# A change to a kernel

A Trainium2 kernel in raw Bass. Each change is traced through the code before it is run; then its result is given, and at the end why.

## The inputs

From the reference program:

~~~python
kernel_name = 'mk_adaln_d1_jaxref_r4_93bb07'
~~~

The reference program's inputs, by name, type and shape:

~~~text
L0_attn_x: float32 [4, 1024, 256]
L0_attn_Wq: float32 [256, 256]
L0_attn_Wk: float32 [256, 256]
L0_attn_Wv: float32 [256, 256]
L0_attn_Wo: float32 [256, 256]
L0_ffn_gate_w: float32 [16, 256]
L0_ffn_w_gate: float32 [16, 256, 128]
L0_ffn_w_up: float32 [16, 256, 128]
L0_ffn_w_down: float32 [16, 128, 256]
L0_ffn_ws_gate: float32 [256, 128]
L0_ffn_ws_up: float32 [256, 128]
L0_ffn_ws_down: float32 [128, 256]
L0_c: float32 [4, 256]
L0_wmod: float32 [256, 1536]
~~~

## The kernel

This version passes the check below. Parts that the changes do not touch are left out, as marked.

~~~python
from contextlib import ExitStack
import concourse.bass as bass
from concourse import mybir
ALU = mybir.AluOpType
ACT = mybir.ActivationFunctionType
AX = mybir.AxisListType
F32 = mybir.dt.float32
BF16 = mybir.dt.bfloat16
I32 = mybir.dt.int32
U32 = mybir.dt.uint32
ds = bass.ds
SP, PE = mybir.EngineType.SP, mybir.EngineType.PE
P = 128
MASKED = -1e30
# ... lines 15 to 21 stand in the diff
    NE, _, M = w_gate.shape
    H, SINKS, WINDOW = 16, 4, 128
    DH = D // H
    SCALE = DH ** -0.5
    TOPK, ROUTE_SCALE = 2, 2.5
    C = D // P
    CH = H // C
    HG = H // 4
    TPB = T // P
    TILES = B * TPB
    GROUP = 4
    GPB = TPB // GROUP
    CAP = B * T // P + 1
# ... lines 35 to 47 stand in the diff
        def sb(name, shape, dt=F32):
            return ctx.enter_context(nc.sbuf_tensor(name, shape, dt))
        def sem(name):
            return ctx.enter_context(nc.semaphore(name))
        slots = nc.dram_tensor("slots", (ROWS, DX), F32, kind="Internal").ap()
        ys = nc.dram_tensor("ys", (TOPK * B * T + NPAD * P, D), F32, kind="Internal").ap()
        mod_rows_out = nc.dram_tensor("mod_rows_out", (B, 4 * D), F32, kind="Internal").ap()
        bank = [ctx.enter_context(nc.psum_tensor(f"bank{i}", [P, 512], F32)) for i in range(8)]
        ident = sb("ident", [P, P])
        ident_b = sb("ident_b", [P, P], BF16)
        before_b = sb("before_b", [P, P], BF16)
        ones_b = sb("ones_b", [P, P], BF16)
# ... lines 60 to 65 left out
        expert_row = sb("expert_row", [P, NE])
# ... lines 67 to 71 left out
        h_flat = h_sb[:].rearrange("p j d -> p (j d)")
# ... lines 73 to 85 left out
        w_gu = sb("w_gu", [P, NE * C * 2 * M])
# ... lines 87 to 92 left out
        wmod_flat = wmod_sb[:].rearrange("p c n -> p (c n)")
        kt_bd = wmod_flat[:, 0:H * P].rearrange("p (c i n) -> p c i n", c=C, i=CH)
        mod_col = sb("mod_col", [P, 2 * C * B])
        GA, SB_, CB, GB = range(4)
# ... lines 97 to 104 left out
        xs = sb("xs", [P, TILES * D])
# ... lines 106 to 146 left out
        sg = sb("sg", [P, UNROLL, M])
        act_sb = sb("act_sb", [P, UNROLL, M])
        act_t = sb("act_t", [P, UNROLL, P])
        logit = sb("logit", [P, TPB, NE])
        top_v = sb("top_v", [P, TPB, 8])
        top_i = sb("top_i", [P, TPB, 8], U32)
        top_if = sb("top_if", [P, GROUP, TOPK])
# ... lines 154 to 160 stand in the diff
        slot_i = sb("slot_i", [P, TOPK, TPB], I32)
        val_all = sb("val_all", [P, TOPK, TILES])
        e_neg = sb("e_neg", [P, TOPK * TILES])
# ... lines 164 to 183 stand in the diff
        xt = p_flat[:, 0:UNROLL * DX].rearrange("p (k d) -> p k d", d=DX)
# ... lines 185 to 194 stand in the diff
        col_ready mod_out mod_in sm_gate_ps sm_gate_sb
        sm_veps sm_rs sm_xnr sm_chain sm_hr sm_proj sm_vps sm_kqr sm_vr sm_log sm_sub sm_exp sm_ptp sm_ptr
        sm_ops sm_or sm_otp sm_otr sm_out sm_done
        at_ch at_xn at_xnt at_h at_q at_k at_v at_qs at_ks at_vs at_log at_sub
        at_exp at_pt at_pts at_o at_on at_ot at_ots at_out at_x
# ... lines 200 to 216 stand in the diff
            return mod_bc[:, ds(b * (4 * D) + kind * D, n * D)]
        class Chain:
            def __init__(self, eng, s, i=0, per=0, at=0):
                self.eng, self.s, self.i, self.per, self.n = eng, s, i, per, at
            def done(self, ins, alone=False):
                ins.then_inc(self.s, 1)
                self.n += 1
                wait = wait_apart if alone else type(self.eng).wait_ge
                wait(self.eng, self.s, self.i * self.per + self.n)
        def wait_apart(eng, s, value):
            eng.wait_ge(s, value)
            if not isinstance(value, int):
                eng.sem_inc(S["waited_apart"], 1)
        def pad_rows(j):
            return pads[:, 2 * j:2 * j + DX]
        def pad_experts(eng, engine, first):
            rows = nc.values_load_multi_w_load_instructions(
                misc[0:1, first:first + NE // 2], (engine,), min_val=0, max_val=ROWS - P,
                skip_runtime_bounds_check_because="a count of at most all tokens, on its expert's first row")[1]
# ... lines 236 to 242 stand in the diff
            return nc.values_load_multi_w_load_instructions(
                tab[0:1, ds(first, n)], (engine,), min_val=0, max_val=top,
                skip_runtime_bounds_check_because="the experts' numbers and tiles are clamped where the table is made")[1]
        block = ctx.enter_context(nc.Block())
        @block.sync
        def _(sp):
# ... lines 249 to 259 left out
            for b in range(B):
                dst = xs[:, b * TPB * D:(b + 1) * TPB * D].rearrange("p (j d) -> p j d", d=D)
                sp.dma_start(dst, x[b].rearrange("(j p) d -> p j d", p=P)).then_inc(ld_x[b], 16)
                if b == 0:
                    sp.dma_start(w_route[:, :, NE:NE + M], chunks(ws_gate)).then_inc(S["ld_ws"], 16)
                    sp.dma_start(w_route[:, :, NE + M:NR], chunks(ws_up)).then_inc(S["ld_ws"], 16)
# ... lines 266 to 269 left out
            for b in range(B):
                sp.dma_start(mod_bc[:, b * 4 * D:(b + 1) * 4 * D],
                             mod_rows_out[b:b + 1, :].to_broadcast([P, 4 * D])).then_inc(S["mod_in"], 16)
            sp.wait_ge(S["sm_done"], 1)
            for b in range(B):
                sp.wait_ge(ld_x[b], 16)
# ... lines 276 to 278 left out
            gu = w_gu[:].rearrange("p (c e m) -> p e c m", c=C, m=2 * M)
            for n, w in enumerate((w_gate, w_up)):
                for c in range(C):
                    sp.dma_start(gu[:, :, c, n * M:(n + 1) * M],
# ... lines 283 to 285 left out
            sp.wait_ge(S["const"], N_CONST)
            for s in range(SPARE):
                r = (NE * CAP + s) * P
                sp.dma_start(slots[r:r + P, :], pad_rows(NE + s)).then_inc(S["pad_dmas"], 16)
            sp.wait_ge(S["tables"], 1)
            pad_experts(sp, SP, 0)
            sp.wait_ge(S["tables"], 2)
            last4, fours = tile_count(sp)
            sp.wait_ge(S["pad_dmas"], 16 * (SPARE + NE))
            for s in scattered:
# ... lines 296 to 301 stand in the diff
                    rows = table(SP, TABLE + t, UNROLL, ROWS - P)
                if n > 0:
# ... lines 304 to 309 stand in the diff
                for k in range(UNROLL):
                    wait_apart(sp, ex_tr_ps[k], n)
                    wait_apart(sp, row_ready[k], n)
                    load(rows[k], k)
# ... lines 314 to 342 stand in the diff
            c.done(pool.memset(ident[:], 0.0))
            c.done(pool.affine_select(out=ident[:], in_=ident[:], pattern=[[-1, P]], compare_op=ALU.not_equal,
                                        fill=1.0, base=0, channel_multiplier=1))
            c.done(pool.memset(minus_half[:], -0.5))
            c.done(pool.memset(head_block[:], 1.0))
            c.done(pool.affine_select(out=head_block[:], in_=head_block[:], pattern=[[-SINKS, H]],
                                      compare_op=ALU.is_ge, fill=0.0, base=0, channel_multiplier=1))
            c.done(pool.affine_select(out=head_block[:], in_=head_block[:], pattern=[[SINKS, H]],
                                      compare_op=ALU.is_ge, fill=0.0, base=SINKS - 1, channel_multiplier=-1))
            c.done(pool.memset(own_rows[:], 1.0))
            c.done(pool.affine_select(out=own_rows[:], in_=own_rows[:], pattern=[[-DH, CH]],
                                      compare_op=ALU.is_ge, fill=0.0, base=0, channel_multiplier=1))
            c.done(pool.affine_select(out=own_rows[:], in_=own_rows[:], pattern=[[DH, CH]],
                                      compare_op=ALU.is_ge, fill=0.0, base=DH - 1, channel_multiplier=-1))
            c.done(pool.tensor_copy(ident_b[:], ident[:]))
            c.done(pool.memset(small_mask_b[:], 0.0))
            c.done(pool.affine_select(out=small_mask_b[:], in_=small_mask_b[:],
                                      pattern=[[-SINKS, B], [0, H], [-1, SINKS]], compare_op=ALU.is_ge,
                                      fill=MASKED, base=0, channel_multiplier=1))
            c.done(pool.affine_select(out=small_mask_b[:], in_=small_mask_b[:],
                                      pattern=[[SINKS, B], [0, H], [0, SINKS]], compare_op=ALU.is_ge,
# ... lines 364 to 368 left out
            c.done(pool.affine_select(out=causal_b[:], in_=causal_b[:], pattern=[[-1, P]], compare_op=ALU.is_ge,
                                      fill=MASKED, base=0, channel_multiplier=1))
            c.done(pool.memset(pick_rows[:], 0.0))
            c.done(pool.affine_select(out=pick_rows[:], in_=pick_rows[:], pattern=[[-1, B], [0, SINKS]],
                                      compare_op=ALU.not_equal, fill=1.0, base=0, channel_multiplier=1))
            c.done(pool.memset(before_b[:], 0.0))
            c.done(pool.affine_select(out=before_b[:], in_=before_b[:], pattern=[[-1, P]], compare_op=ALU.is_ge,
                                      fill=1.0, base=0, channel_multiplier=1))
            c.done(pool.memset(ones_b[:], 1.0))
            c.done(pool.memset(v_aug[:], 1.0))
            c.done(pool.memset(counted_b[:], 0.0))
            c.done(pool.memset(pads[:, 0:D], 0.0))
            c.done(pool.memset(pads[:, D:], -1.0))
            c.done(pool.iota(token2[:], pattern=[[2 * P, TILES]], base=0, channel_multiplier=2,
                             allow_small_or_imprecise_dtypes=True))
            c.done(pool.iota(pads[:, D::2], pattern=[[P, NPAD]], base=TOPK * B * T - 1, channel_multiplier=1,
                             allow_small_or_imprecise_dtypes=True))
            c.done(pool.memset(ones_row[:], 1.0))
            c.done(pool.iota(expert_no[:], pattern=[[1, NE]], base=0, channel_multiplier=0,
# ... lines 388 to 397 stand in the diff
                pool.tensor_tensor(rstd[:, r], veps[:, r], minus_half[:, r], ALU.pow).then_inc(S["ln_rstd"], 1)
            def scatter(j):
                for k in range(TOPK):
# ... lines 401 to 411 left out
            for b in range(B):
                rsqrt(b, 1, NORMED[1])
                if b > 0:
                    pool.wait_ge(S["slots_ready"], b * GPB)
# ... lines 416 to 418 left out
                pool.tensor_tensor(wsd_gated[:], wsd_sb[:], mbc(b, GB), ALU.mult).then_inc(S["wsd_ready"], 1)
                if b > 0:
                    scatter(GROUP + 2)
                    scatter(GROUP + 3)
# ... lines 423 to 425 left out
                pool.wait_ge(S["slots_ready"], b * GPB + 1)
# ... lines 427 to 430 left out
            pool.wait_ge(S["slots_ready"], B * GPB)
            for j in range(GROUP, TPB):
                scatter(j)
            pool.wait_ge(S["tables"], 2)
            last4, fours = tile_count(pool)
# ... lines 436 to 453 stand in the diff
            act.dma_start(wmod_sb[:], w_mod.rearrange("(c p) n -> p c n", p=P)).then_inc(S["ld_wmod"], 16)
            for b in range(B):
                act.dma_start(sm_q[b * SINKS:(b + 1) * SINKS, :], x[b, T - P - SINKS:T - P, :])\
# ... lines 457 to 464 left out
            act.activation(sm_p[:], sm_p[:], ACT.Exp, scale=SCALE).then_inc(S["sm_exp"], 1)
# ... lines 466 to 469 left out
            act.wait_ge(S["const"], N_CONST)
# ... lines 471 to 480 left out
            def at_exp(b, g):
                act.wait_ge(S["at_sub"], b * (HG + 1) + g + 1)
                if g == HG:
                    act.activation(p_sink[:], p_sink[:], ACT.Exp, scale=SCALE).then_inc(S["at_exp"], 1)
# ... lines 485 to 497 left out
            def second_keys(b, heads):
                for i in heads:
                    last = act.activation(kt_bd[:, 1, i, :], bank[4][:, 2 * P:3 * P], ACT.Copy,
                                          scale=own_rows[:, i:i + 1])
# ... lines 502 to 553 left out
            act.wait_ge(S["tables"], 1)
            pad_experts(act, mybir.EngineType.Activation, NE // 2)
            act.activation(e_neg[:], val_all[:].rearrange("p k t -> p (k t)"), ACT.Exp, scale=-1.0)\
                .then_inc(S["e_ready"], 1)
            act.activation(silu_first[:], ones_row[0:1, 0:1], ACT.Silu)
            act.wait_ge(S["tables"], 2)
            last4, fours = tile_count(act)
            def ex_h(k, n):
                act.wait_ge(ex_tr_ps[k], n)
                copy(ht[:, k, :, :].rearrange("p c n -> p (c n)"), bank[k % 2][:, 0:D]).then_inc(ex_ht[k], 1)
            def ex_weights(k, e):
                copy(w_now[:, k % 2, :, :], w_gu[:].rearrange("p (c n) -> p c n", c=C)[:, :, ds(e, 2 * M)])\
                    .then_inc(ex_w[k], 1)
# ... lines 567 to 572 stand in the diff
            ex_weights(0, e[0])
            ex_h(0, 1)
            for t in range(SURE):
                k, n = t % UNROLL, t // UNROLL + 1
                if k == UNROLL - 1:
                    e = table(ACTE, t + 1, UNROLL, (NE - 1) * 2 * M)
# ... lines 579 to 584 stand in the diff
                for k in range(UNROLL - 1):
                    ex_weights(k + 1, e[k])
                    ex_h(k + 1, n)
                    ex_s(k, n)
# ... lines 589 to 602 stand in the diff
            def transpose(o, i):
                n = i.shape[0]
                return nc.tensor.transpose(o, i, ident[0:n, 0:n])
# ... lines 606 to 617 left out
            for s in range(2 * C):
                for k in range(C):
                    last = mm(bank[2][:, s * B:(s + 1) * B], wmod_sb[:, k, s * P:(s + 1) * P], cond_t[:, k, :],
# ... lines 621 to 653 left out
            pe.wait_ge(S["const"], N_CONST)
# ... lines 655 to 752 left out
            def gate_up(b, j, first=False):
# ... lines 754 to 757 left out
                for k in range(C):
                    last = mm(bank[1][:, 0:NR], ht[:, (j - 1) % UNROLL, k, :], w_route[:, k, :],
# ... lines 760 to 766 left out
            def down(b, j, first=False):
# ... lines 768 to 770 left out
                if not first or j >= 4:
                    pe.wait_ge(S["y_added"], b * TPB + j - 3)
                if j == 2 or j == GROUP + 2:
                    pe.wait_ge(S["rank_read"], b * GPB + j // GROUP)
                mm(bank[3][:, 0:D], act_t[:, (j - 3) % UNROLL, :], wsd_gated[:], start=True, stop=True)\
# ... lines 776 to 785 stand in the diff
                for i in range(GROUP - 1):
                    last = mm(bank[3][:, D + (i + 1) * NE:D + GROUP * NE], ones_b[:],
                              mask_b[:, i:i + 1, :].to_broadcast([P, GROUP - 1 - i, NE]), start=False,
                              stop=(i == GROUP - 2), skip_group_check=True)
# ... lines 790 to 850 left out
            down(B, 0)
            act_tr(B, 1)
# ... lines 853 to 860 stand in the diff
            def ex_tr(k, n):
                pe.wait_ge(xt_in[k], n * 16)
# ... lines 863 to 865 left out
            def ex_gu(k, n):
                pe.wait_ge(ex_ht[k], n)
                for half in range(2):
                    for c in range(C):
                        last = mm(bank[2 + k % 2][:, half * P:(half + 1) * P],
                                  w_now[:, k % 2, c, half * M:(half + 1) * M],
                                  ht[:, k, c, :], start=(c == 0), stop=(c == C - 1))
                last.then_inc(ex_gu_ps[k], 1)
            def ex_dn(k, e, n):
                pe.wait_ge(ex_act_sb[k], n)
                mm(bank[6 + k % 2][:, 0:D], act_t[:, k, :], w_dn[:, ds(e, D)], start=True, stop=True)\
                    .then_inc(ex_y_ps[k], 1)
            e = table(PE, 0, UNROLL, (NE - 1) * 2 * M)
            ex_tr(0, 1)
# ... lines 880 to 885 stand in the diff
                if k == 0 and t > 0:
                    e = table(PE, t, UNROLL, (NE - 1) * 2 * M)
            with pe.Fori(SURE // UNROLL, fours) as u:
                e = table(PE, u * UNROLL - 1, UNROLL + 1, (NE - 1) * 2 * M)
# ... lines 890 to 894 left out
            e = table(PE, last4 * UNROLL + UNROLL - 1, 1, (NE - 1) * 2 * M)
            ex_dn(UNROLL - 1, e[0], fours)
        @block.vector
        def _(dve):
# ... lines 899 to 901 left out
            def at_norm(b, at):
                at.done(v.bn_stats(at_stats[:], xcols(b * TPB + TPB - 1)), alone=True)
                at.done(v.bn_aggr(at_mv[:], at_stats[:]))
                v.tensor_scalar(at_rs[:, 0:1], at_mv[:, 1:2], EPS, None, ALU.add).then_inc(S["ln_veps"], 1)
            def at_xn(b):
                dve.wait_ge(S["ln_rstd"], norm_no(b, "a"))
                v.tensor_scalar(at_xn_sb[:], xcols(b * TPB + TPB - 1), at_mv[:, 0:1], at_rs[:, 1:2], ALU.subtract,
                                ALU.mult).then_inc(S["at_xn"], 1)
            def at_modulate(b):
                dve.wait_ge(S["at_xnt"], b + 1)
                for k in range(C):
                    v.tensor_scalar(at_ht[:, k, :], bank[7][:, k * P:(k + 1) * P],
                                    mod_col[:, ds(b + (C + k) * B, 1)], mod_col[:, ds(b + k * B, 1)],
                                    ALU.mult, ALU.add).then_inc(S["at_h"], 1)
            def at_keys(b):
                dve.wait_ge(S["at_k"], b + 1)
                v.tensor_tensor(kt_bd[:, 0, :, :], bank[5][:, 0:P].unsqueeze(1).to_broadcast([P, CH, P]),
                                own_rows[:].unsqueeze(2).to_broadcast([P, CH, P]), ALU.mult).then_inc(S["at_ks"], 1)
# ... lines 920 to 922 left out
            def at_less_max(b, g, at):
# ... lines 924 to 927 left out
                v.tensor_scalar(less_max[:, hs], m_all[:, hs], -SCALE, None, ALU.mult).then_inc(S["at_sub"], 1)
# ... lines 929 to 937 left out
            def at_add(b, at):
# ... lines 939 to 941 left out
                v.tensor_tensor(tail, tail, o_g[:], ALU.add).then_inc(S["at_x"], 1)
            def norm_stats(b, n, ln):
                r = range(TPB)[NORMED[n]]
                for j in r:
                    v.bn_stats(st[:, j, :], xcols(b * TPB + j)).then_inc(S["ln_ch"], 1)
# ... lines 947 to 954 left out
            def h_tile(b, j, first):
                dve.wait_ge(S["ln_rstd"], norm_no(b, 0 if j < 2 else 1 if j < TPB - 1 else 2))
                v.scalar_tensor_tensor(centred[:, j % 2, :], xcols(b * TPB + j), mv[:, j, 0:1], mbc(b, CB),
                                       ALU.subtract, ALU.mult).then_inc(S["h_cent"], 1)
                if not first:
                    dve.wait_ge(scattered[j // 2], b * (2 * 16 * TOPK))
                wait_apart(dve, S["h_cent"], b * TPB + j + 1)
                v.scalar_tensor_tensor(h_sb[:, j, 0:D], centred[:, j % 2, :], rstd[:, j:j + 1], mbc(b, SB_),
                                       ALU.mult, ALU.add).then_inc(S["h_ready"], 1)
            def activation(b, j):
                k = (j - 1) % TPB
                dve.wait_ge(S["tanh_ready"], b * TPB + j)
                v.scalar_tensor_tensor(act_sb[:, k % UNROLL, :], sg[:, k % UNROLL, :], 1.0, bank[1][:, NE + M:NR],
                                       ALU.add, ALU.mult).then_inc(S["act_ch"], 1)
                v.tensor_scalar(logit[:, k, :], bank[1][:, 0:NE], SATURATED, None, ALU.min)\
                    .then_inc(S["lg_ready"], 1)
                wait_apart(dve, S["act_ch"], b * TPB + j)
                v.scalar_tensor_tensor(act_sb[:, k % UNROLL, :], bank[1][:, NE:NE + M], 0.5,
                                       act_sb[:, k % UNROLL, :], ALU.mult, ALU.mult).then_inc(S["act_ready"], 1)
                wait_apart(dve, S["lg_ready"], b * TPB + j)
                v.max(top_v[:, k, :], logit[:, k, :]).then_inc(S["top_ch"], 1)
                wait_apart(dve, S["top_ch"], b * (2 * TPB) + 2 * j - 1)
                v.max_index(top_i[:, k, :], top_v[:, k, :], logit[:, k, :]).then_inc(S["top_ch"], 1)
            def add_y(b, j):
                dve.wait_ge(S["y_ps"], b * TPB + j - 2)
                x = xcols(b * TPB + j - 3)
                v.tensor_tensor(x, x, bank[3][:, 0:D], ALU.add).then_inc(S["y_added"], 1)
            def chosen(b, j):
                first = b * TPB + j - GROUP
                g = 1 if j == 0 else 0
                r = slice(g * GROUP, (g + 1) * GROUP)
                rt = Chain(dve, S["rt_ch"], b, GPB * RT_CH, -g * RT_CH)
                dve.wait_ge(S["top_ch"], b * (2 * TPB) + 2 * j)
                v.tensor_copy(val_all[:, :, ds(first, GROUP)], top_v[:, r, 0:TOPK].rearrange("p t k -> p k t"))\
                    .then_inc(S["rt_ch"], 1)
                rt.n += 1
                rt.done(v.tensor_copy(top_if[:], top_i[:, r, 0:TOPK]))
                for n in range(TOPK):
                    rt.done(v.tensor_tensor(hot[:, n, :, :], expert_no[:].unsqueeze(1).to_broadcast([P, GROUP, NE]),
                                            top_if[:, :, n:n + 1].to_broadcast([P, GROUP, NE]), ALU.is_equal))
                for col, src in ((D, token2[:, ds(first, GROUP)]), (D + 1, top_if[:, :, 0])):
                    v.tensor_copy(h_sb[:, r, col], src).then_inc(S["rt_ch"], 1)
                    rt.n += 1
                v.tensor_tensor(mask_b[:], hot[:, 0, :, :], hot[:, 1, :, :], ALU.add).then_inc(S["masks"], 1)
                dve.wait_ge(S["masks"], b * GPB + 1 - g)
                rt.done(v.tensor_reduce(mask_sum[:], mask_b[:].rearrange("p t e -> p e t"), AX.X, ALU.add))
# ... lines 1001 to 1008 stand in the diff
                wait_apart(dve, S["y_ps"], b * TPB + j - 2)
                v.tensor_tensor(place[:], bank[3][:, D:D + GROUP * NE].rearrange("p (t e) -> p t e", e=NE),
                                expert_row[:].unsqueeze(1).to_broadcast([P, GROUP, NE]), ALU.add)\
# ... lines 1012 to 1014 left out
            def placed(b, j, rt):
                g = 1 if j == 1 else 0
                dve.wait_ge(S["rank_read"], b * GPB + 1 - g)
                for n in range(TOPK):
                    rt.done(v.tensor_tensor(at_place[:, n, :, :], place[:], hot[:, n, :, :], ALU.mult))
                rt.done(v.tensor_reduce(slot_f[:], at_place[:], AX.X, ALU.add))
                r = slice(g * GROUP, (g + 1) * GROUP)
# ... lines 1022 to 1026 left out
            v.tensor_scalar(sm_rstd[:, 0:1], sm_mv[:, 1:2], EPS, None, ALU.add).then_inc(S["sm_veps"], 1)
# ... lines 1028 to 1036 left out
            for k in range(C):
                view = bank[0][:, k * 2 * NB:(k + 1) * 2 * NB].rearrange("p (n b i) -> p n b i", n=2, b=B)
                for b in range(B):
                    v.tensor_scalar(sm_h[:, k, :, b, :], view[:, :, b, :],
                                    mod_col[:, (C + k) * B + b:(C + k) * B + b + 1],
                                    mod_col[:, k * B + b:k * B + b + 1], ALU.mult, ALU.add).then_inc(S["sm_hr"], 1)
# ... lines 1043 to 1064 left out
            dve.wait_ge(S["const"], N_CONST)
# ... lines 1066 to 1073 left out
            dve.wait_ge(S["const"], N_CONST)
# ... lines 1075 to 1091 left out
            dve.wait_ge(ld_x[0], 16)
            at, ln = Chain(dve, S["at_ch"]), Chain(dve, S["ln_ch"])
# ... lines 1094 to 1105 left out
            v.tensor_tensor(sm_x1, sm_x1, sm_q, ALU.add).then_inc(S["sm_done"], 1)
            dve.wait_ge(S["mod_in"], 16 * B)
            dve.wait_ge(S["ld_ws"], 48)
            for b in range(B):
# ... lines 1110 to 1115 left out
                if not first:
                    rt = chosen(b, 0)
# ... lines 1118 to 1144 left out
                if b + 1 < B:
                    dve.wait_ge(ld_x[b + 1], 16)
                    at_norm(b + 1, at)
                    norm_stats(b + 1, 0, ln)
                rt = chosen(b, 4)
# ... lines 1150 to 1160 left out
                placed(b, 5, rt)
# ... lines 1162 to 1173 left out
            rt = chosen(B, 0)
            ranked(B, 1, rt)
            placed(B, 1, rt)
# ... lines 1177 to 1215 stand in the diff
                dve.wait_ge(ex_silu[k], n)
                v.tensor_tensor(act_t[:, k, :], bank[2 + k % 2][:, P:2 * P], sg[:, k, :], ALU.mult)\
                    .then_inc(ex_act_sb[k], 1)
            def ex_y(k, n, stored):
                dve.wait_ge(ex_y_ps[k], n)
                if stored is not None:
                    dve.wait_ge(y_out[k], stored * 16)
                v.tensor_copy(y_sb[:, k, :], bank[6 + k % 2][:, 0:D]).then_inc(ex_y_sb[k], 1)
            def rows(t, col, k, n):
# ... lines 1225 to 1236 stand in the diff
                    wait_apart(dve, y_out[k], u * 16)
                    rows(u * UNROLL + k, SURE + k, k, n)
                    ex_y((k - 2) % UNROLL, n if k >= 2 else u, u if k >= 2 else u - 1)
# ... lines 1240 to 1254 stand in the diff
        "L0_ffn_w_up", "L0_ffn_w_down", "L0_ffn_ws_gate", "L0_ffn_ws_up", "L0_ffn_ws_down", "L0_c", "L0_wmod"]
_OUTS = [((4, 1024, 256), "float32")]
def kernel(**inputs):
# ... lines 1258 to 1272 left out
    got = tuple(r.results[0][f"out_{i}_dram"] for i in range(len(_OUTS)))
    return got[0]
~~~

## The check

Each version is built for the chip and then run in the instruction-level simulator with its race detector on. The run must end, and the outputs must be finite and agree with the reference within bounds. A version can fail by a data race, a semaphore race, a deadlock, NaN or inf, wrong values, a read of memory that it has not written, or a refusal by the build. The simulator fills memory that was never written with NaN and refuses most reads of bytes that still belong to an earlier tile. The race detector takes semaphore waits and drains, with what follows from them, as order. Queue order serves between TensorE's matmuls and transposes, except in the row-tile case below; on another engine it does not order a compute instruction's write after an earlier compute instruction's read, whatever the distance. It also counts as data races, when nothing orders them, two engines on one PSUM bank and 32-partition quadrant, reads included; two matmuls from different row tiles of one tiling mode into one bank and quadrant; and two Pool instructions in which different Q7 cores both read or both write the same 16 partitions, the cores being counted from each operand's start partition. A wait on an engine's compute instruction covers its earlier compute instructions. Most reads of SBUF or PSUM bytes last written under another tensor's name are refused, padding included.

## Change 1, to the kernel above

~~~diff
--- before.py
+++ after.py
@@ -15,7 +15,6 @@
 EPS = 1e-5
 SATURATED = 16.6355
 UNROLL = 4
-SPARE = 2 * UNROLL
 def bass_adaln_attention_moe(nc, x, wq, wk, wv, wo, gate_w, w_gate, w_up, w_down, ws_gate, ws_up,
                              ws_down, cond, w_mod, out):
     B, T, D = x.shape
@@ -35,13 +34,18 @@
     MAX_TILES = (B * T * TOPK - NE) // P + NE
     MAX_TILES += -MAX_TILES % UNROLL
     MIN_TILES = B * T * TOPK // P
+    SURE = MIN_TILES + UNROLL
+    SPARE = SURE + 2 * UNROLL - MIN_TILES
     TABLE = MAX_TILES + UNROLL
     ROWS = (NE * CAP + SPARE) * P
     NB = B * SINKS
     DA = DH + 1
     DX = D + 2
     NPAD = NE + SPARE
-    SURE = MIN_TILES - UNROLL
+    HALVES = B * GPB
+    SEG = HALVES * NE
+    PER_HALF = GROUP * P * TOPK // P
+    ROUND = 2.0 ** 23
     NR = NE + 2 * M
     assert WINDOW == P and D == 2 * P and M == P and H * SINKS == 64
     with ExitStack() as ctx:
@@ -154,7 +158,7 @@
         hot = sb("hot", [P, TOPK, GROUP, NE])
         mask_b = sb("mask_b", [P, GROUP, NE], BF16)
         mask_sum = sb("mask_sum", [P, NE])
-        counted_b = sb("counted_b", [P, 2, NE], BF16)
+        counted_b = sb("counted_b", [P, HALVES + 1, NE], BF16)
         place = sb("place", [P, GROUP, NE])
         at_place = sb("at_place", [P, TOPK, GROUP, NE])
         slot_f = sb("slot_f", [P, TOPK, GROUP])
@@ -164,20 +168,22 @@
         score = sb("score", [P, TOPK, TILES])
         total = sb("total", [P, TILES])
         w_tok = sb("w_tok", [P, TOPK * TILES])
-        steps_no = sb("steps_no", [P, TABLE])
-        row_no = sb("row_no", [P, CAP - 1])
-        n_e = sb("n_e", [P, NE])
-        over = sb("over", [P, NE, CAP - 1])
-        nt_e = sb("nt_e", [P, NE])
-        ones_row = sb("ones_row", [P, NE])
-        end_e = sb("end_e", [P, NE])
+        tile_no = sb("tile_no", [P, 1])
+        ones_row = sb("ones_row", [P, SEG])
+        seg_step = sb("seg_step", [P, SEG])
         tile_e = sb("tile_e", [P, TABLE])
-        jump = sb("jump", [1, NE])
-        past = wmod_flat[:, 0:TABLE * NE].rearrange("p (t e) -> p t e", e=NE)
-        past_jump = wmod_flat[0:1, TABLE * NE:2 * TABLE * NE].rearrange("p (t e) -> p t e", e=NE)
-        past_rows = sb("past_rows", [1, TABLE])
-        n_over = sb("n_over", [1, MAX_TILES // UNROLL])
-        n_fours = sb("n_fours", [1, 1])
+        table_mem = [wmod_flat[:, n * 2 * P:n * 2 * P + 2 * P] for n in range(6)]
+        seg_c = table_mem[0][:, 0:SEG]
+        seg_k = table_mem[1][:, 0:NE + SEG]
+        seg_n = table_mem[2][:, 0:SEG]
+        seg_end = table_mem[3][:, 0:SEG]
+        seg_at = table_mem[4][:, 0:SEG + 1]
+        seg_sel = table_mem[5].rearrange("p (n s) -> p n s", n=2)
+        seg_jump = table_mem[0][:, SEG:2 * SEG]
+        seg_sum = sb("seg_sum", [P, 2])
+        seg_val = sb("seg_val", [P, 2])
+        seg_diag = sb("seg_diag", [P, 2, P], BF16)
+        n_fours = sb("n_fours", [1, 2])
         silu_first = sb("silu_first", [1, 1])
         tab = sb("tab", [1, 2 * TABLE], I32)
         misc = sb("misc", [1, NE + 1], I32)
@@ -185,10 +191,21 @@
         pt_flat = pt_win[:].rearrange("p h n -> p (h n)")
         y_sb = pt_flat[:, 0:UNROLL * D].rearrange("p (k d) -> p k d", d=D)
         row_i = sb("row_i", [P, SURE + UNROLL], I32)
-        QUAD = 4
-        RING = NE * C * 2 * M // (QUAD * TOPK * D)
-        LAST_QUAD = TILES - QUAD
-        got = w_gu[:].rearrange("p (t n d) -> p t n d", n=TOPK, d=D)
+        PAIR = 2
+        PAIRS = TILES // PAIR
+        AHEAD = 2 * (HALVES - 2)
+        got_mem = [h_flat[:, n * 1024:(n + 1) * 1024] for n in range(2)]
+        got_mem += [wmod_flat[:, n * 1024:(n + 1) * 1024] for n in range(3)] + [pt_flat[:, 1024:2048]]
+        RING = len(got_mem)
+        got_mem = [got_mem[p % RING] for p in range(AHEAD)]
+        got_mem += [w_gu[:, n * 1024:(n + 1) * 1024] for n in range(PAIRS - AHEAD)]
+        got_pair = [m.rearrange("p (t n d) -> p t n d", t=PAIR, n=TOPK) for m in got_mem]
+        def half_loaded(h):
+            return (h + 1) * PER_HALF + NE
+        def weigh_at(t):
+            d, odd = divmod(t - half_loaded(0) - 2 * PAIR, 2)
+            return d if d >= 0 and not odd and d < TILES else None
+        HEAD = sum(weigh_at(t) is not None for t in range(SURE))
         names = """
         ld_cond ld_wmod ld_small ld_wqk ld_wv ld_ws ld_exp x_small pad_dmas
         const setup_t cond_ready mod_ps mod_rows mod_ready col_ps
@@ -200,17 +217,20 @@
         ln_ch ln_veps ln_rstd h_cent h_ready wsd_ready
         tr_ps tr_sb gu_ps tanh_ready act_ch act_ready aps_ready act_t_sb y_ps y_added lg_ready top_ch rt_ch masks rank_ps
         rank_read slots_ready
-        cnt_ps tb tables waited_apart e_ready part_ready both_ready gated_ready out_ready saved
+        cnt_ps seg_ready seg_ps tb tables waited_apart e_ready part_ready both_ready gated_ready out_ready saved
         """.split()
         S = {n: sem(n) for n in names}
         ld_x = [sem(f"ld_x{b}") for b in range(B)]
         (xt_in, ex_tr_ps, ex_ht, ex_gu_ps, ex_silu, ex_act_sb, ex_w, ex_y_ps, ex_y_sb, row_ready,
-         y_out, got_in) = [
+         y_out) = [
             [sem(f"{n}{k}") for k in range(UNROLL)] for n in """
             xt_in ex_tr_ps ex_ht ex_gu_ps ex_silu ex_act_sb ex_w ex_y_ps ex_y_sb row_ready
-            y_out got_in""".split()]
+            y_out""".split()]
         scattered = [sem(f"scattered{j}") for j in range(0, TPB, 2)]
-        got_last = ld_x
+        got_in = [sem(f"got_in{r}") for r in range(RING)]
+        got_last = ld_x[0:PAIR]
+        def got(d, n):
+            return got_pair[d // PAIR][:, d % PAIR, n, :]
         def xcols(t):
             return xs[:, ds(t * D, D)]
         def mbc(b, kind, n=1):
@@ -236,7 +256,7 @@
             for j, row in enumerate(rows):
                 eng.dma_start(slots[ds(row, P), :], pad_rows(first + j)).then_inc(S["pad_dmas"], 16)
         def tile_count(eng):
-            last4 = eng.value_load(misc[0:1, NE:NE + 1], min_val=MIN_TILES // UNROLL - 1,
+            last4 = eng.value_load(misc[0:1, NE:NE + 1], min_val=SURE // UNROLL,
                                    max_val=MAX_TILES // UNROLL - 1)
             return last4, eng.snap(last4 + 1)
         def table(engine, first, n, top):
@@ -296,6 +316,18 @@
                 sp.wait_ge(s, 2 * 16 * TOPK * B)
             def load(row, k):
                 sp.dma_start(xt[:, k, :], slots[ds(row, P), :]).then_inc(xt_in[k], 16)
+            def load_rows(p):
+                t = p * PAIR
+                sp.dma_start(got_pair[p], ys[t * TOPK * P:(t + PAIR) * TOPK * P, :]
+                             .rearrange("(t p n) d -> p t n d", t=PAIR, n=TOPK)).then_inc(got_in[p % RING], 16)
+            def save(t, n):
+                sp.wait_ge(S["out_ready"], t + n)
+                b, j = divmod(t, TPB)
+                sp.dma_start(out[b, j * P:(j + n) * P, :].rearrange("(t p) d -> p t d", p=P),
+                             xs[:, t * D:(t + n) * D].rearrange("p (t d) -> p t d", d=D)).then_inc(S["saved"], 16)
+            def half_done(h):
+                for k in range(UNROLL):
+                    sp.wait_ge(y_out[k], half_loaded(h) // UNROLL * 16)
             for t in range(SURE + UNROLL):
                 k, n = t % UNROLL, t // UNROLL
                 if k == 0:
@@ -304,6 +336,18 @@
                     sp.wait_ge(ex_tr_ps[k], n)
                     sp.wait_ge(row_ready[k], n)
                 load(rows[k], k)
+                h, at = divmod(t - half_loaded(0), PER_HALF)
+                if 0 <= h < HALVES - 3 and at < 2:
+                    if at == 0:
+                        half_done(h)
+                    load_rows(2 * h + at)
+                h = h - 2
+                if h >= 0 and at == 0:
+                    save(h * GROUP, GROUP)
+            h = HALVES - 3
+            half_done(h)
+            load_rows(2 * h)
+            load_rows(2 * h + 1)
             with sp.Fori(SURE // UNROLL, fours) as u:
                 rows = table(SP, u * UNROLL + TABLE + UNROLL, UNROLL, ROWS - P)
                 n = sp.snap(u + 1)
@@ -314,29 +358,18 @@
             for k in range(UNROLL):
                 wait_apart(sp, y_out[k], fours * 16)
                 wait_apart(sp, xt_in[k], fours * 16 + 16)
-            def load_rows(t, n):
-                at = t % (RING * QUAD)
-                sp.dma_start(got[:, at:at + n, :, :],
-                             ys[t * TOPK * P:(t + n) * TOPK * P, :].rearrange("(t p n) d -> p t n d", t=n, n=TOPK))\
-                    .then_inc(got_in[t // QUAD % RING] if n == QUAD else got_last[t - LAST_QUAD], 16)
-            def save(t, n):
-                sp.wait_ge(S["out_ready"], t + n)
-                b, j = divmod(t, TPB)
-                sp.dma_start(out[b, j * P:(j + n) * P, :].rearrange("(t p) d -> p t d", p=P),
-                             xs[:, t * D:(t + n) * D].rearrange("p (t d) -> p t d", d=D)).then_inc(S["saved"], 16)
-            for q in range(RING):
-                load_rows(q * QUAD, QUAD)
-            for t in range(0, LAST_QUAD, QUAD):
-                save(t, QUAD)
-                ahead = t + RING * QUAD
-                if ahead < LAST_QUAD:
-                    load_rows(ahead, QUAD)
-                elif ahead == LAST_QUAD:
-                    for i in range(QUAD):
-                        load_rows(ahead + i, 1)
-            for t in range(LAST_QUAD, TILES):
+            for p in range(AHEAD, PAIRS - 1):
+                load_rows(p)
+            p = PAIRS - 1
+            for i in range(PAIR):
+                t = p * PAIR + i
+                sp.dma_start(got_pair[p][:, i], ys[t * TOPK * P:(t + 1) * TOPK * P, :]
+                             .rearrange("(p n) d -> p n d", n=TOPK)).then_inc(got_last[i], 16)
+            for t in range(HALVES // 2 * GROUP - GROUP, TILES - GROUP, GROUP):
+                save(t, GROUP)
+            for t in range(TILES - GROUP, TILES):
                 save(t, 1)
-            sp.wait_ge(S["saved"], 16 * (LAST_QUAD // QUAD + QUAD))
+            sp.wait_ge(S["saved"], 16 * (HALVES - 1 + GROUP))
         @block.gpsimd
         def _(pool):
             c = Chain(pool, S["const"])
@@ -388,10 +421,10 @@
                              allow_small_or_imprecise_dtypes=True))
             c.done(pool.iota(expert_row[:], pattern=[[CAP * P, NE]], base=0, channel_multiplier=0,
                              allow_small_or_imprecise_dtypes=True))
-            c.done(pool.iota(steps_no[:], pattern=[[1, TABLE]], base=0, channel_multiplier=0,
+            c.done(pool.iota(tile_no[:], pattern=[[0, 1]], base=0, channel_multiplier=1,
                              allow_small_or_imprecise_dtypes=True))
-            c.done(pool.iota(row_no[:], pattern=[[P, CAP - 1]], base=0, channel_multiplier=0,
-                             allow_small_or_imprecise_dtypes=True))
+            c.done(pool.memset(seg_step[:], 1.0))
+            c.done(pool.memset(seg_step[:, NE - 1:SEG - 1:NE], 1.0 - NE))
             assert c.n == N_CONST
             def rsqrt(b, n, r):
                 pool.wait_ge(S["ln_veps"], norm_no(b, n))
@@ -436,18 +469,22 @@
             def put(t, k):
                 pool.indirect_dma_start(out=ys, out_offset=bass.IndirectOffsetOnAxis(ap=row_i[:, t:t + 1], axis=0),
                                         in_=y_sb[:, k, :], in_offset=None).then_inc(y_out[k], 16)
+            def add_out(d):
+                pool.wait_ge(S["gated_ready"], d + 1)
+                pool.tensor_tensor(xcols(d), xcols(d), got(d, 0), ALU.add).then_inc(S["out_ready"], 1)
             for t in range(SURE):
                 pool.wait_ge(ex_y_sb[t % UNROLL], t // UNROLL + 1)
                 put(t, t % UNROLL)
+                d = weigh_at(t - 2)
+                if d is not None:
+                    add_out(d)
             with pool.Fori(SURE // UNROLL, fours) as u:
                 n = pool.snap(u + 1)
                 for k in range(UNROLL):
                     wait_apart(pool, ex_y_sb[k], n)
                     put(SURE + k, k)
-            for t in range(TILES):
-                pool.wait_ge(S["gated_ready"], t + 1)
-                pool.tensor_tensor(xcols(t), xcols(t), got[:, t % (RING * QUAD), 0, :], ALU.add)\
-                    .then_inc(S["out_ready"], 1)
+            for d in range(sum(weigh_at(t - 2) is not None for t in range(SURE)), TILES):
+                add_out(d)
         @block.scalar
         def _(act):
             copy = lambda o, i: act.activation(o, i, ACT.Copy)
@@ -567,6 +604,16 @@
             def ex_s(k, n):
                 act.wait_ge(ex_gu_ps[k], n)
                 act.activation(sg[:, k, :], bank[2 + k % 2][:, 0:P], ACT.Silu).then_inc(ex_silu[k], 1)
+            def weigh(d):
+                p, i = divmod(d, PAIR)
+                if p < PAIRS - 1:
+                    act.wait_ge(got_in[p % RING], 16 * (p // RING + 1))
+                else:
+                    act.wait_ge(got_last[i], 2 * 16)
+                if d >= 2:
+                    act.wait_ge(S["both_ready"], d - 1)
+                act.activation(bank[4 + d % 2][:, 0:D], got(d, 0), ACT.Copy, scale=w_tok[:, d:d + 1])\
+                    .then_inc(S["part_ready"], 1)
             act.wait_ge(S["ld_exp"], 16 * (2 * C + 1))
             ACTE = mybir.EngineType.Activation
             e = table(ACTE, 0, UNROLL, (NE - 1) * 2 * M)
@@ -579,6 +626,9 @@
                 ex_weights((k + 1) % UNROLL, e[(k + 1) % UNROLL])
                 ex_h((k + 1) % UNROLL, n if k < UNROLL - 1 else n + 1)
                 ex_s(k, n)
+                d = weigh_at(t)
+                if d is not None:
+                    weigh(d)
             with act.Fori(SURE // UNROLL, fours) as u:
                 e = table(ACTE, u * UNROLL + 1, UNROLL, (NE - 1) * 2 * M)
                 n = act.snap(u + 1)
@@ -589,14 +639,8 @@
                 ex_weights(0, e[UNROLL - 1])
                 ex_h(0, n + 1)
                 ex_s(UNROLL - 1, n)
-            for t in range(TILES):
-                q, k = t // QUAD, t % (RING * QUAD)
-                if t < LAST_QUAD:
-                    act.wait_ge(got_in[q % RING], 16 * (q // RING + 1))
-                else:
-                    act.wait_ge(got_last[t - LAST_QUAD], 2 * 16)
-                act.activation(got[:, k, 0, :], got[:, k, 0, :], ACT.Copy, scale=w_tok[:, t:t + 1])\
-                    .then_inc(S["part_ready"], 1)
+            for d in range(HEAD, TILES):
+                weigh(d)
         @block.tensor
         def _(pe):
             mm = nc.tensor.matmul
@@ -776,10 +820,11 @@
                     .then_inc(S["y_ps"], 1)
             def rank(b, j):
                 g = 1 if j == 1 else 0
-                pe.wait_ge(S["masks"], b * GPB + 1 - g)
+                half = b * GPB - g
+                pe.wait_ge(S["masks"], half + 1)
                 pe.wait_ge(S["y_added"], b * TPB + j - 3)
                 o = bank[3][:, D:D + GROUP * NE]
-                mm(o, ones_b[:], counted_b[:, g, :].unsqueeze(1).to_broadcast([P, GROUP, NE]), start=True,
+                mm(o, ones_b[:], counted_b[:, half, :].unsqueeze(1).to_broadcast([P, GROUP, NE]), start=True,
                    stop=False, skip_group_check=True)
                 last = mm(o, before_b[:], mask_b[:].rearrange("p t e -> p (t e)"), start=False, stop=False,
                           skip_group_check=True)
@@ -853,8 +898,12 @@
             rank(B, 1)
             down(B, 1)
             pe.wait_ge(S["rt_ch"], RT_CH * GPB * B - AFTER_COUNTED)
-            mm(bank[0][:, 0:NE], ones_b[:], counted_b[:, 0, :], start=True, stop=True).then_inc(S["cnt_ps"], 1)
+            mm(bank[0][:, 0:SEG], ones_b[:], counted_b[:, 1:, :].rearrange("p l e -> p (l e)"), start=True, stop=True)\
+                .then_inc(S["cnt_ps"], 1)
             down(B, 2)
+            pe.wait_ge(S["seg_ready"], 1)
+            mm(bank[4][:, 0:2 * P], ones_b[:], seg_diag[:].rearrange("p n t -> p (n t)"), start=True, stop=True)\
+                .then_inc(S["seg_ps"], 1)
             pe.wait_ge(S["tables"], 2)
             pe.wait_ge(S["ld_exp"], 16 * (2 * C + 1))
             last4, fours = tile_count(pe)
@@ -880,6 +929,8 @@
             for t in range(SURE):
                 k, n = t % UNROLL, t // UNROLL + 1
                 ex_tr((k + 1) % UNROLL, n if k < UNROLL - 1 else n + 1)
+                if t == 1:
+                    pe.wait_ge(S["y_added"], TILES)
                 ex_gu(k, n)
                 if t >= 1:
                     ex_dn((k - 1) % UNROLL, e[(k - 1) % UNROLL], n if k >= 1 else n - 1)
@@ -1001,8 +1052,9 @@
                 return rt
             def ranked(b, j, rt):
                 g = 1 if j == 1 else 0
+                half = b * GPB - g
                 def count():
-                    rt.done(v.tensor_tensor(counted_b[:, 1 - g, :], counted_b[:, g, :], mask_sum[:], ALU.add))
+                    rt.done(v.tensor_tensor(counted_b[:, half + 1, :], counted_b[:, half, :], mask_sum[:], ALU.add))
                 if b == B:
                     count()
                 dve.wait_ge(S["rank_ps"], b * GPB + 1 - g)
@@ -1177,39 +1229,57 @@
             dve.wait_ge(S["cnt_ps"], 1)
             dve.wait_ge(S["slots_ready"], B * GPB)
             tb = Chain(dve, S["tb"])
-            tb.done(v.tensor_copy(n_e[:], bank[0][:, 0:NE]))
-            v.tensor_tensor(misc[:, 0:NE], n_e[0:1, :], expert_row[0:1, :], ALU.add).then_inc(S["tables"], 1)
+            v.tensor_tensor(misc[:, 0:NE], bank[0][0:1, SEG - NE:SEG], expert_row[0:1, :], ALU.add)\
+                .then_inc(S["tables"], 1)
+            v.memset(seg_k[:, 0:NE], 0.0).then_inc(S["tb"], 1)
+            tb.n += 1
+            tb.done(v.tensor_scalar(seg_c, bank[0][:, 0:SEG], 1.0 / P, (P - 1) / (2.0 * P), ALU.mult, ALU.add))
+            tb.done(v.tensor_scalar(seg_c, seg_c, ROUND, None, ALU.add))
+            tb.done(v.tensor_scalar(seg_k[:, NE:], seg_c, -ROUND, None, ALU.add))
+            tb.done(v.tensor_tensor(seg_n, seg_k[:, NE:], seg_k[:, 0:SEG], ALU.subtract))
+            tb.done(v.tensor_tensor_scan(seg_end, ones_row[:], seg_n, 0.0, ALU.mult, ALU.add))
+            v.tensor_scalar(seg_at[:, SEG:], seg_end[:, SEG - 1:], -1.0, None, ALU.mult).then_inc(S["tb"], 1)
+            tb.n += 1
+            tb.done(v.tensor_tensor(seg_at[:, 0:SEG], seg_k[:, NE:], seg_end, ALU.subtract))
+            v.scalar_tensor_tensor(seg_sel[:, 0, :], seg_end, tile_no[:], seg_step[:], ALU.is_le, ALU.mult)\
+                .then_inc(S["tb"], 1)
+            tb.n += 1
+            tb.done(v.tensor_tensor(seg_jump, seg_at[:, 1:], seg_at[:, 0:SEG], ALU.subtract))
+            tb.done(v.scalar_tensor_tensor(seg_sel[:, 1, :], seg_end, tile_no[:], seg_jump, ALU.is_le, ALU.mult))
+            tb.done(v.tensor_reduce(seg_sum[:], seg_sel, AX.X, ALU.add))
+            v.tensor_copy(seg_val[:, 0:1], seg_sum[:, 0:1]).then_inc(S["tb"], 1)
+            tb.n += 1
+            tb.done(v.scalar_tensor_tensor(seg_val[:, 1:2], seg_sum[:, 1:2], tile_no[:], seg_at[:, 0:1], ALU.add,
+                                           ALU.add))
+            v.tensor_tensor(seg_diag[:], ident[:].unsqueeze(1).to_broadcast([P, 2, P]),
+                            seg_val[:].unsqueeze(2).to_broadcast([P, 2, P]), ALU.mult).then_inc(S["seg_ready"], 1)
+            tb.done(v.tensor_scalar(n_fours[:, 0:1], seg_end[0:1, SEG - 1:], 1.0 / UNROLL, -2.5 / UNROLL, ALU.mult,
+                                    ALU.add))
+            tb.done(v.tensor_scalar(n_fours[:, 1:2], n_fours[:, 0:1], ROUND, None, ALU.add))
+            tb.done(v.tensor_scalar(misc[:, NE:NE + 1], n_fours[:, 1:2], -ROUND, float(SURE // UNROLL), ALU.add,
+                                    ALU.max))
             add_y(B, 1)
-            tb.done(v.tensor_tensor(over[:], n_e[:].unsqueeze(2).to_broadcast([P, NE, CAP - 1]),
-                                    row_no[:].unsqueeze(1).to_broadcast([P, NE, CAP - 1]), ALU.is_gt))
-            tb.done(v.tensor_reduce(nt_e[:], over[:], AX.X, ALU.add))
-            tb.done(v.tensor_tensor_scan(end_e[:], ones_row[:], nt_e[:], 0.0, ALU.mult, ALU.add))
-            tb.done(v.tensor_scalar(jump[:], nt_e[0:1, :], -float(P), float(CAP * P), ALU.mult, ALU.add))
-            tb.done(v.tensor_tensor(past, steps_no[:].unsqueeze(2).to_broadcast([P, TABLE, NE]),
-                                    end_e[:].unsqueeze(1).to_broadcast([P, TABLE, NE]), ALU.is_ge))
-            tb.done(v.tensor_tensor(past_jump, past[0:1, :, :], jump[:].unsqueeze(1).to_broadcast([1, TABLE, NE]),
-                                    ALU.mult))
-            tb.done(v.tensor_reduce(past_rows[:], past_jump, AX.X, ALU.add))
-            tb.done(v.tensor_reduce(tile_e[:], past, AX.X, ALU.add))
-            tb.done(v.tensor_tensor(n_over[:], end_e[0:1, NE - 1:NE].to_broadcast([1, MAX_TILES // UNROLL]),
-                                    steps_no[0:1, 0:MAX_TILES:UNROLL], ALU.is_gt))
-            tb.done(v.tensor_scalar(tile_e[:], tile_e[:], float(NE - 1), None, ALU.min))
-            tb.done(v.tensor_reduce(n_fours[:], n_over[:], AX.X, ALU.add))
-            tb.done(v.tensor_scalar(tab[:, 0:TABLE], tile_e[0:1, :], float(2 * M), None, ALU.mult))
-            tb.done(v.scalar_tensor_tensor(tab[:, TABLE:2 * TABLE], steps_no[0:1, :], float(P), past_rows[:], ALU.mult,
-                                           ALU.add))
+            dve.wait_ge(S["seg_ps"], 1)
+            tb.done(v.tensor_copy(tile_e[:], bank[4][:, 0:TABLE]))
+            v.tensor_scalar(tab[:, 0:TABLE], bank[4][0:1, 0:TABLE], NE - 1.0, 2.0 * M, ALU.min, ALU.mult)\
+                .then_inc(S["tb"], 1)
+            tb.n += 1
+            tb.done(v.scalar_tensor_tensor(seg_n[0:1, 0:TABLE], tile_e[0:1, :], float(CAP),
+                                           bank[4][0:1, P:P + TABLE], ALU.mult, ALU.add))
+            v.tensor_scalar(tab[:, TABLE:2 * TABLE], seg_n[0:1, 0:TABLE], float(P), None, ALU.mult)\
+                .then_inc(S["tables"], 1)
             add_y(B, 2)
-            v.tensor_scalar(misc[:, NE:NE + 1], n_fours[:], -1.0, None, ALU.add).then_inc(S["tables"], 1)
-            dve.wait_ge(S["e_ready"], 1)
-            sc = score[:].rearrange("p k t -> p (k t)")
-            tb.done(v.tensor_scalar(e_neg[:], e_neg[:], 1.0, None, ALU.add))
-            tb.done(v.reciprocal(sc, e_neg[:]))
-            tb.done(v.tensor_tensor(total[:], score[:, 0, :], score[:, 1, :], ALU.add))
-            tb.done(v.tensor_scalar(total[:], total[:], 1e-20, None, ALU.add))
-            tb.done(v.reciprocal(total[:], total[:]))
-            for n in range(TOPK):
-                tb.done(v.scalar_tensor_tensor(w_tok[:, n * TILES:(n + 1) * TILES], score[:, n, :], ROUTE_SCALE,
-                                              total[:], ALU.mult, ALU.mult))
+            def token_weights():
+                dve.wait_ge(S["e_ready"], 1)
+                sc = score[:].rearrange("p k t -> p (k t)")
+                tb.done(v.tensor_scalar(e_neg[:], e_neg[:], 1.0, None, ALU.add))
+                tb.done(v.reciprocal(sc, e_neg[:]))
+                tb.done(v.tensor_tensor(total[:], score[:, 0, :], score[:, 1, :], ALU.add))
+                tb.done(v.tensor_scalar(total[:], total[:], 1e-20, None, ALU.add))
+                tb.done(v.reciprocal(total[:], total[:]))
+                for n in range(TOPK):
+                    tb.done(v.scalar_tensor_tensor(w_tok[:, n * TILES:(n + 1) * TILES], score[:, n, :], ROUTE_SCALE,
+                                                  total[:], ALU.mult, ALU.mult))
             dve.wait_ge(S["tables"], 2)
             last4, fours = tile_count(dve)
             def ex_act(k, n):
@@ -1225,12 +1295,26 @@
                 dve.wait_ge(xt_in[k], n * 16)
                 v.scalar_tensor_tensor(row_i[:, col:col + 1], xt[:, k, D + 1:DX], tile_e[:, ds(t, 1)],
                                        xt[:, k, D:D + 1], ALU.not_equal, ALU.add).then_inc(row_ready[k], 1)
+            def both(d):
+                dve.wait_ge(S["part_ready"], d + 1)
+                v.scalar_tensor_tensor(bank[4 + d % 2][:, D:2 * D], got(d, 1), w_tok[:, d + TILES:d + TILES + 1],
+                                       bank[4 + d % 2][:, 0:D], ALU.mult, ALU.add).then_inc(S["both_ready"], 1)
+            def gated(d):
+                dve.wait_ge(S["both_ready"], d + 1)
+                v.tensor_tensor(got(d, 0), bank[4 + d % 2][:, D:2 * D], mbc(d // TPB, GB), ALU.mult)\
+                    .then_inc(S["gated_ready"], 1)
             for t in range(SURE):
                 k, n = t % UNROLL, t // UNROLL + 1
                 rows(t, t, k, n)
                 if t >= 2:
                     ex_y((t - 2) % UNROLL, (t - 2) // UNROLL + 1, (t - 2) // UNROLL if t - 2 >= UNROLL else None)
                 ex_act(k, n)
+                if weigh_at(t) is not None:
+                    both(weigh_at(t))
+                if weigh_at(t - 1) is not None:
+                    gated(weigh_at(t - 1))
+                if t == UNROLL:
+                    token_weights()
             with dve.Fori(SURE // UNROLL, fours) as u:
                 n = dve.snap(u + 1)
                 for k in range(UNROLL):
@@ -1240,15 +1324,10 @@
                     ex_act(k, n)
             ex_y(UNROLL - 2, fours, last4)
             ex_y(UNROLL - 1, fours, last4)
-            for t in range(TILES):
-                k = t % (RING * QUAD)
-                dve.wait_ge(S["part_ready"], t + 1)
-                v.scalar_tensor_tensor(got[:, k, 1, :], got[:, k, 1, :], w_tok[:, t + TILES:t + TILES + 1],
-                                       got[:, k, 0, :], ALU.mult, ALU.add).then_inc(S["both_ready"], 1)
-                dve.wait_ge(S["both_ready"], t + 1)
-                v.tensor_tensor(got[:, k, 0, :], got[:, k, 1, :], mbc(t // TPB, GB), ALU.mult)\
-                    .then_inc(S["gated_ready"], 1)
-N_CONST = 31
+            for d in range(HEAD, TILES):
+                both(d)
+                gated(d)
+N_CONST = 32
 RT_CH = 11
 AFTER_COUNTED = 3
 _INS = ["L0_attn_x", "L0_attn_Wq", "L0_attn_Wk", "L0_attn_Wv", "L0_attn_Wo", "L0_ffn_gate_w", "L0_ffn_w_gate",
~~~

### Trace

1. The diff, in order.
- Constants: SURE is MIN_TILES+UNROLL, with SPARE, HALVES, SEG, PER_HALF and ROUND.
- Buffers: counted_b grows to HALVES+1 rows. The old table tensors become views of wmod_flat plus seg_sum, seg_val, seg_diag, tile_no and seg_step. The gather ring becomes pairs in h_flat, wmod_flat, pt_flat and w_gu.
- Semaphores: seg_ready and seg_ps are added, got_in gets RING entries, and got_last is ld_x[0:2].
- tile_count has a new minimum.
- SP: load_rows, save and half_done move into the tile loop, and the tail is rewritten.
- Pool: new constants, and add_out inside the loop.
- ACT: weigh(d) writes banks 4/5.
- PE: count matmul of width SEG, segment matmul into bank 4, y_added wait at t == 1.
- DVE: counts by half, a new table, token_weights moved, both/gated in the loop.
- N_CONST is 32.

2. Numbers. The output shape gives B=4, T=1024, D=256, so TPB=8, TILES=32, GPB=2, HALVES=8. `seg_sel` splits 256 columns in two and meets `seg_end` of width SEG, so SEG=128 and NE=16. Then MIN_TILES=64, MAX_TILES=80, SURE=68, SPARE=12, TABLE=84, PER_HALF=8, RING=6, PAIRS=16, AHEAD=12. half_loaded(0)=24 and half_loaded(h)=24+8h.

3. N_CONST: two iotas go, and one iota and two memsets come. 31-2+3=32, as set.

4. Counting. `half = b * GPB - g` runs 0..7. The code reads counted_b[half] and writes half+1, up to row 8 of 9, and row 0 comes from the memset. PE waits rt_ch for 88-3=85, the eighth increment of the last half, which is count(). The matmul over rows 1..8 is 128 columns. Closed.

5. Is the table arithmetic right? c/128+127/256 rounded by adding 2^23 in its own instruction gives 0 for c=0, 1 for 1 and 128, and 2 for 129: a ceiling with no ties. seg_step is 1-16 at 15, 31, ..., 111, so the passed sum is the segment modulo 16, and 16 past the end. Row: seg_at[s]+t = k_s-end_s+t is the tile within its expert. Past the end it is t-end. For end=64, last4 = max(15,17) = 17, fours=18, and the last load is tile 75: spare row 11 of 12. bf16 holds these small integers exactly. The table is sound.

6. DVE order in the table. Each unwaited write that increments `tb` is counted with `tb.n += 1`, and the next done() wait covers it. One PSUM input is used per instruction.

7. Does the new PE wait block? down(B,2) waits y_added 31, which add_y(B,1) gives before DVE waits seg_ps. No cycle there. Since `tables` now reaches 2 before add_y(B,2), bank 3 could be overwritten by ex_gu(1). `pe.wait_ge(S["y_added"], TILES)` at t == 1 orders it.

8. Main loop, first trips. SP at index t does `sp.wait_ge(ex_tr_ps[k], n)`, `sp.wait_ge(row_ready[k], n)` with n=t//4, then `load(rows[k], k)`. So index t loads tile t, and it waits for tile t-4. DVE at index t does `rows(t, t, k, n)`, which starts with `dve.wait_ge(xt_in[k], n * 16)` for n=t//4+1. Only then does it run `ex_y((t - 2) % UNROLL, ...)`. For t=0..23 the SP part adds nothing, since h is negative.

9. SP at t=24. divmod(0, 8) gives h=0, at=0. After load(24) comes half_done(0): `sp.wait_ge(y_out[k], half_loaded(h) // UNROLL * 16)` = 96 for each k. Can y_out[3] reach 96? It needs six puts from slot 3: tiles 3, 7, 11, 15, 19, 23. Pool put(23) waits ex_y_sb[3] >= 6, which is ex_y of tile 23.

10. DVE runs ex_y of tile 23 at its index 25. Before it, rows(25) waits xt_in[1] >= 7*16=112. Loads into slot 1 are at SP indices 1, 5, 9, 13, 17, 21, 25, so the seventh is index 25. SP sits in half_done(0) at index 24 and has issued six, leaving xt_in[1] at 96.

11. Can another queue break the ring? xt_in is raised only by SP's load, and the load for index 25 stands after half_done in SP's program order. put(23) has no other source: Pool's loop reaches t=23 and waits. y_out[2] needs tile 22, whose ex_y is at DVE index 24 after load(24), so it completes. y_out[3] stays at 80. The cycle is SP half_done(0) → Pool put(23) → DVE ex_y(23) → DVE rows(25) → SP load(25). It depends on no data and no timing.

12. Weighing banks. weigh(d) waits `both_ready` >= d-1, which covers both(d-2) but not gated(d-2), a reader of the same bank. Within SURE the tile chain orders them. In the tail, weigh(22) against gated(20) on bank 4 is unordered. It lies beyond the stop, since weigh(0) waits got_in[0], whose load follows half_done(0).

13. Saves. The loop saves at t=40, 48, 56, 64: starts 0, 4, 8, 12. The tail range(12, 28, 4) writes start 12 again, and 12 saves stand against a final wait for 11. This also lies beyond the stop.

14. Ring reuse: pair 6 loads at t=48, after save(0,4) at t=40 waited out_ready 4. That covers d=0..3. Closed.

15. Weighing. Steps 12 and 13 hold possible races, but both need the gather to start. The cycle of steps 9 to 11 stops every queue before that, on every schedule. Nothing earlier shows a fault. The forecast is a hang at SP's tile 24.

Verdict before the run: it deadlocks (chance of passing: 3 in 100).

### Result

The version deadlocked.

~~~text
DeadlockException: Deadlock detected!
simulate(): machine quiescent with 29 timeline(s) still parked — deadlock:
  core 0 I-1415: parked on SemWait { wait: SyncWait { sync_type: semaphore, id: 236, ant_name: Some("ex_y_sb3"), wait_mode: sem_ge_imm, wait_value: Some(6), wait_reg: None }, receive_overhead_ns: 8 }
  core 0 I-2447: parked on SemWait { wait: SyncWait { sync_type: semaphore, id: 206, ant_name: Some("ex_tr_ps1"), wait_mode: sem_ge_imm, wait_value: Some(7), wait_reg: None }, receive_overhead_ns: 8 }
  core 0 I-414: parked on SemWait { wait: SyncWait { sync_type: semaphore, id: 244, ant_name: Some("y_out3"), wait_mode: sem_ge_imm, wait_value: Some(96), wait_reg: None }, receive_overhead_ns: 0 }
  core 0 I-4396: parked on SemWait { wait: SyncWait { sync_type: semaphore, id: 202, ant_name: Some("xt_in1"), wait_mode: sem_ge_imm, wait_value: Some(112), wait_reg: None }, receive_overhead_ns: 29 }
  core 0 I-6546: parked on SemWait { wait: SyncWait { sync_type: semaphore, id: 217, ant_name: Some("ex_silu0"), wait_mode: sem_ge_imm, wait_value: Some(7), wait_reg: None }, receive_overhead_ns: 7 }
[cut]
~~~

## Trying a fix

Steps 9 to 11 found this: y_out3 is parked at 96, ex_y_sb3 at 6, xt_in1 at 112. half_done(0) must stand after load(25), so the schedule moves by PAIR. The slips of steps 12 and 13, bank reuse and the doubled save, are mended too.

~~~diff
--- before.py
+++ after.py
@@ -337,5 +337,5 @@
                     sp.wait_ge(row_ready[k], n)
                 load(rows[k], k)
-                h, at = divmod(t - half_loaded(0), PER_HALF)
+                h, at = divmod(t - half_loaded(0) - PAIR, PER_HALF)
                 if 0 <= h < HALVES - 3 and at < 2:
                     if at == 0:
@@ -366,5 +366,5 @@
                 sp.dma_start(got_pair[p][:, i], ys[t * TOPK * P:(t + 1) * TOPK * P, :]
                              .rearrange("(p n) d -> p n d", n=TOPK)).then_inc(got_last[i], 16)
-            for t in range(HALVES // 2 * GROUP - GROUP, TILES - GROUP, GROUP):
+            for t in range(HALVES // 2 * GROUP, TILES - GROUP, GROUP):
                 save(t, GROUP)
             for t in range(TILES - GROUP, TILES):
@@ -612,5 +612,5 @@
                     act.wait_ge(got_last[i], 2 * 16)
                 if d >= 2:
-                    act.wait_ge(S["both_ready"], d - 1)
+                    act.wait_ge(S["gated_ready"], d - 1)
                 act.activation(bank[4 + d % 2][:, 0:D], got(d, 0), ACT.Copy, scale=w_tok[:, d:d + 1])\
                     .then_inc(S["part_ready"], 1)
~~~

half_done(h) now runs after load(26+8h), past the load(25+8h) that the awaited result needs, and before weigh(4h) at index 28+8h. Saves fall at 42, 50, 58 and 66; seven groups and four single tiles match the final count of 11. The gated_ready wait protects both PSUM halves and forms no cycle. The main risk is a hidden fault in the table or in reused buffers, which no run has reached yet. Chance of passing: 82 in 100.

The patched version passed the check.

The run confirms that the shift by PAIR ends the deadlock and that the whole patch passes; it was not run on a chip. It cures the fault. The `gated_ready` and save hunks were not tested alone. It gives up gathers two tiles earlier and `weigh(d)` beside `gated(d-2)`; a shift of one would also follow load 25. "which no run has reached yet" is false of the table: the first run had passed it.

## Why change 1 failed

A wait must not precede, on its own queue, an issue that its own increment needs. The rule comes from the order of the code, and the message confirms it. Before the change the gathers stood after the tile loops, behind the waits for `fours * 16`, so every tile load was already issued. The same semaphore cycle would hang a chip (not run).

The trace in hindsight. The forecast was right; steps 9 to 11 decided it. Step 11's ring is a true cycle of dependences, but not where the queues park. DVE stops earlier, in `ex_act` of tile 24 on `ex_silu0` at 7, and the parked `xt_in1` wait at 112 is PE's `ex_tr` of tile 25, a second path to load 25 that the trace does not name. ACT waits for `ex_tr_ps1` at 7 before `ex_s` of tile 24. Steps 9 and 10's 96, 112 and six puts recount correctly.

Step 12's second fault is real in the code and was never reached. In the patched version `weigh(d)` waits for `gated_ready` at d-1, which orders both the first product and the later `both(d)` after `gated(d-2)`. Step 13's 12 saves against a wait for 11 are also real in the code; the patched version saves 4 groups in the loop, 3 in the tail and 4 single tiles, which is 11. The runs show neither fault by itself.

To carry over. When a wait for finished work moves into the loop that issues that work's inputs, count how many later issues the other engines need before they finish the awaited item, and check that those issues stand ahead of the wait on the queue.
